# A change to a kernel

A Trainium2 kernel in raw Bass. Each change is traced through the code before it is run; then its result is given, and at the end why.

## The inputs

From the reference program:

~~~python
kernel_name = 'mk_seq_postln_d1_jaxref_r8_093476'
_drawn_inputs = setup_inputs
def setup_inputs(seed: int=0):
    np.random.seed(seed)
    _w = jnp.asarray
    def _L0_attn_setup():
        import jax, jax.numpy as jnp
        import numpy as np
        HIDDEN = 256
        HEADS = 16
        HEAD_DIM = HIDDEN // HEADS
        NEG = -10000000000.0
        key = jax.random.key(seed)
        k1, k2, k3 = jax.random.split(key, 3)
        x = jax.random.normal(k1, (2, 256, HIDDEN), dtype=jnp.float32)
        w_qkv = jax.random.normal(k2, (HIDDEN, 3 * HIDDEN), dtype=jnp.float32) / np.sqrt(HIDDEN)
        w_out = jax.random.normal(k3, (HIDDEN, HIDDEN), dtype=jnp.float32) / np.sqrt(HIDDEN)
        return {'x': x, 'w_qkv': w_qkv, 'w_out': w_out}
    _L0_attn_in = _L0_attn_setup()
    def _L0_ffn_setup():
        import jax, jax.numpy as jnp
        import numpy as np
        NUM_EXPERTS = 32
        TOP_K = 4
        HIDDEN = 256
        INTER = 96
        key = jax.random.key(seed)
        k1, k2, k3, k4 = jax.random.split(key, 4)
        hidden_states = jax.random.normal(k1, (4, 64, HIDDEN), dtype=jnp.float32)
        gate = jax.random.normal(k2, (HIDDEN, NUM_EXPERTS), dtype=jnp.float32) * 0.02
        gate_up_proj = jax.random.normal(k3, (NUM_EXPERTS, HIDDEN, 2 * INTER), dtype=jnp.float32) * 0.02
        down_proj = jax.random.normal(k4, (NUM_EXPERTS, INTER, HIDDEN), dtype=jnp.float32) * 0.02
        return {'hidden_states': hidden_states, 'gate': gate, 'gate_up_proj': gate_up_proj, 'down_proj': down_proj}
    _L0_ffn_in = _L0_ffn_setup()
    _d = {'L0_attn_x': _L0_attn_in['x'], 'L0_attn_w_qkv': _L0_attn_in['w_qkv'], 'L0_attn_w_out': _L0_attn_in['w_out'], 'L0_ffn_gate': _L0_ffn_in['gate'], 'L0_ffn_gate_up_proj': _L0_ffn_in['gate_up_proj'], 'L0_ffn_down_proj': _L0_ffn_in['down_proj']}
    _x0 = _d['L0_attn_x']
    _d['L0_attn_x'] = jax.random.normal(jax.random.fold_in(jax.random.key(seed), 1), (4, 512, 256), dtype=_x0.dtype)
    del _x0
    return _d
def setup_inputs(seed=0):
    import zlib
    import numpy as np
    out = dict(_drawn_inputs(seed))
    spreads = {}
    factors = {'L0_ffn_gate': 8.0, 'L0_ffn_gate_up_proj': 8.0, 'L0_ffn_down_proj': 8.0}
    for name, (base, spread) in spreads.items():
        noise = np.random.default_rng([zlib.crc32(name.encode()), seed]).standard_normal(out[name].shape)
        drawn = base * np.exp(spread * noise) if base else spread * noise
        out[name] = jnp.asarray(drawn.astype(out[name].dtype))
    for name, factor in factors.items():
        out[name] = (out[name] * factor).astype(out[name].dtype)
    return out
~~~

## The kernel

This version passes the check below. Parts that the changes do not touch are left out, as marked.

~~~python
from contextlib import ExitStack
import concourse.bass as bass
from concourse import mybir
ALU = mybir.AluOpType
ACT = mybir.ActivationFunctionType
AX = mybir.AxisListType
F32 = mybir.dt.float32
BF16 = mybir.dt.bfloat16
I32 = mybir.dt.int32
B, S, D = 4, 512, 256
H, HD = 16, 16
NE, FF = 32, 96
NT = B * S // 128
EPS = 1e-5
RG = 3
LAG = 4
NPT = 4
TOPK = 4
HALF = 64
CAP = B * S + 128
ROW = D + 4
NXG = 22
WROW = 4 * FF + D
PE_MASKED = 28
WEIGHTS = ((0, 3, 75), (3, 3, 80), (6, 3, 120), (9, 3, 125), (12, 3, 130), (15, 4, 142), (19, 3, 145), (22, 3, 160),
           (25, 3, 163), (28, 4, 165))
NY = 22
PADDING = 1 << 20
LN_EXP_SET = 6
PAIRS = 8 * B
SPLITS = ((0, 3, 0), (48, 2, 1), (80, 1, 2))
QUADS = PAIRS // 2
PV_TILES = [(0,), (1,), (3, 2)]
EARLY = -(-((B - 1) * S * TOPK - 127 * NE) // 128) // 2 * 2
TILES = EARLY + (B * S * TOPK // HALF + NE - 2 * EARLY) // 2
TOGETHER = 8
ROUNDS = TILES // 2
FILLS = 4
ACT_FILLS = 12
CONSTS = ("ones", "idf1", "idf", "mneg0", "mneg", "idb", "low", "ui1", "ui2", "ui", "iot", "jcol", "ds", "onef",
          "pad0", "pad", "xp0", "v1")
READY = {name: n + 1 for n, name in enumerate(CONSTS)}
MISC = ("xt", "qk", "v", "xg", "wot", "wog", "sendmax", "norm", "att", "proj", "place", "count", "ends", "table",
        "ecount", "eends", "etable")
def make_plan():
    plan = [("inputs",), ("x", 1)]
    rows, placed = [], set()
    agenda = []
    def put(slot, *units):
        agenda.extend((slot, u) for u in units)
        agenda.sort(key=lambda entry: entry[0])
# ... lines 52 to 82 left out
    def run_slot(slot, most):
        due = [entry for entry in agenda if entry[0] <= slot]
        for entry in due:
            if entry[1][0] in MISC:
                if not most:
                    continue
                most -= 1
            agenda.remove(entry)
            follow(slot, entry[1])
# ... lines 92 to 110 left out
    put(15, ("x", 2))
    put(50, ("x", 3))
    put(5, ("small",))
    put(24, ("wot",))
    put(27, ("wog",))
    for b in range(B):
        put(max(5 * (8 * b - 2) + 4, 14), ("xg", b))
# ... lines 118 to 147 left out
    plan += rows
    plan += [("early",)]
    plan += [("rows", B - 1, q, k) for q in range(2) for k in range(TOPK)]
    plan += [("fill", n) for n in range(ACT_FILLS, NE, FILLS)]
    plan += [("count",), ("ends",), ("table",)]
    plan += [("rows", B - 1, q, k) for q in range(2, 4) for k in range(TOPK)]
    return plan
class Steps:
    def __init__(self):
        self.n = 0
    def one(self):
        self.n += 1
        return 1
def build(nc, x, w_qkv, w_out, gate, gup, dwn, out):
    ctx = ExitStack()
    with ctx:
        def sb(name, shape, dt):
            return ctx.enter_context(nc.sbuf_tensor(name, shape, dt))
        def sem(name):
            return ctx.enter_context(nc.semaphore(name))
        base = (nc.sbuf_base + 63) // 64 * 64
# ... lines 169 to 171 left out
        def at(name, shape, dt):
            n = 2 if dt == BF16 else 4
            for d in shape[1:]:
                n *= d
            t = nc.alloc_sbuf_tensor_at(name, shape, dt, offset=place[0])
            place[0] += (n + 63) // 64 * 64
            assert place[0] <= base + region, (name, place[0] - base)
            return t
        X = sb("X", [128, NT, D], F32)
        GT = sb("GT", [128, 2, NE], F32)
        MX = sb("MX", [128, 4, 4, 4], F32)
        NM = sb("NM", [16, 2, 2, 128], BF16)
        ST = sb("ST", [128, NT, 6], F32)
        MV = sb("MV", [128, NT, 2], F32)
        RS = sb("RS", [128, NT], F32)
        RZ = sb("RZ", [128, NT], F32)
        VE = sb("VE", [128, NT], F32)
        idf = sb("idf", [128, 128], F32)
        idb = sb("idb", [128, 128], BF16)
        mneg = sb("mneg", [128, 2, 128], BF16)
        XL = sb("XL", [128, B, 4, NE], F32)
        CS = sb("CS", [128, NE], F32)
        WOT = sb("WOT", [128, 2, D], F32)
        XP = sb("XP", [128, 4, TOPK, ROW], F32)
        LG = sb("LG", [128, 4, NE], F32)
        T8 = sb("T8", [128, 4, 8], F32)
        IX = sb("IX", [128, 4, 8], mybir.dt.uint32)
        IE = sb("IE", [128, 16], F32)
        OH = sb("OH", [128, 16, NE], F32)
        MB = sb("MB", [128, NT, NE], BF16)
        POS = sb("POS", [128, 4, NE], F32)
        BASE = sb("BASE", [128, 2, NE], F32)
        RF = sb("RF", [128, 16], F32)
        RI = sb("RI", [128, 2, 16], I32)
        EW = sb("EW", [128, 2, 4, TOPK], F32)
        SW = sb("SW", [128, 2, 4], F32)
        DS = sb("DS", [128, NT * TOPK], I32)
        iot = sb("iot", [128, NE], F32)
        jcol = sb("jcol", [128, 1], F32)
        ones = sb("ones", [128, 128], BF16)
        low = sb("low", [128, 128], BF16)
        ui = sb("ui", [NE, 3 * NE], BF16)
        onef = sb("onef", [128, 128], F32)
        pad = sb("pad", [128, ROW], F32)
        NC = sb("NC", [NE, 1], F32)
        NI = sb("NI", [NE, 2], I32)
        NB = sb("NB", [NE, 128], BF16)
        EB = sb("EB", [NE, 128], BF16)
        EU = sb("EU", [NE, 3], F32)
        UB = sb("UB", [NE, 128], BF16)
        EN = POS[:, :, :].rearrange("p q n -> p (q n)")
        TF = sb("TF", [128, 8], F32)
        TI = WOT[0:2, 0, 0:2 * (TILES - EARLY)].bitcast(I32)
        ETI = WOT[0:2, 1, 0:EARLY].bitcast(I32)
        FI = sb("FI", [1, NE], I32)
        DM = sb("DM", [1, 1], F32)
        W = at("W", [128, NE * WROW], F32)
        w_end = place[0]
        place[0] = base + 6 * WROW * 4
        XT = at("XT", [128, 2, 2, S], F32)
        WQ = at("WQ", [128, 2, 3 * D], F32)
        PA = at("PA", [128, 2, 3, 512], BF16)
        RE = at("RE", [128, 2, 512], F32)
        QS, KS, V = [None] * RG, [None] * RG, [None] * 2
# ... lines 236 to 243 left out
        PT = at("PT", [128, NPT, 5, 512], F32)
        at_at = place[0]
        AT = at("AT", [128, 2, 512], F32)
        AN = at("AN", [128, 4, D], F32)
        WO = at("WO", [128, 2, D + NE], F32)
        RAW = at("RAW", [128, 2, 512], F32)
        SM = at("SM", [128, 2, 16], F32)
        place[0] = w_end
        XG = at("XG", [128, NXG, ROW], F32)
        XGT = at("XGT", [128, 2, 2, 2, 128], F32)
        SG = at("SG", [128, 2, FF], F32)
        HH = at("HH", [128, 4, FF], F32)
        HT = at("HT", [FF, 2, 2, 128], F32)
        Y = at("Y", [128, NY, D], F32)
        WG = at("WG", [128, 4, 4 * FF], F32)
        WD = at("WD", [128, 4, D], F32)
        assert place[0] <= at_at, "the buffers of the experts end before those of the last chain"
        place[0] = base
        YL = at("YL", [128, NT // 2, 2, TOPK, D], F32)
        DG = at("DG", [128, NT, 128], F32)
        assert place[0] <= w_end, "the diagonals end with the weights"
        PS = ctx.enter_context(nc.psum_tensor("PS", [128, 8, 512], F32))
        SC = nc.dram_tensor("scratch_qk", [2, B, 2, 3, HD, 8, S], BF16)
        XS = nc.dram_tensor("scratch_slots", [NE * CAP + 128, ROW], F32)
        YK = nc.dram_tensor("scratch_y", [B * S * TOPK, D], F32)
# ... lines 269 to 272 left out
        plan = make_plan()
# ... lines 274 to 290 left out
        consts = sem("consts")
# ... lines 292 to 302 left out
        pv_full, raw_out, sum_recip = sem("pv_full"), sem("raw_out"), sem("sum_recip")
        ln_var, ln_rs, ln_bias, ln_out = sem("ln_var"), sem("ln_rs"), sem("ln_bias"), sem("ln_out")
        top_diff, top_exp, top_mask = sem("top_diff"), sem("top_exp"), sem("top_mask")
        row_of, fill_at = sem("row_of"), sem("fill_at")
        xp_row, xp_drain, xp_weight, xp_index = (sem(n) for n in ("xp_row", "xp_drain", "xp_weight", "xp_index"))
        xs_out = [sem(f"xs_out{q}") for q in range(4)]
        fill_out = sem("fill_out")
        tile_at, early_at = sem("tile_at"), sem("early_at")
        dve_step, act_step, pool_step = sem("dve_step"), sem("act_step"), sem("pool_step")
        xg_in = [sem(f"xg_in{r}") for r in range(NXG)]
        xgt_full, xgt_out = sem("xgt_full"), sem("xgt_out")
        gu_full, sg_out, hh_out = sem("gu_full"), sem("sg_out"), sem("hh_out")
        ht_full, ht_out = sem("ht_full"), sem("ht_out")
        y_full, y_out = sem("y_full"), sem("y_out")
# ... lines 317 to 321 left out
        def full(u):
            k, n = bank[u]
            return misc_full[k], n + 1
        def free(u):
            k, n = bank[u]
            return misc_free[k], n + 1
        def wait_misc(e, u):
            k, n = bank[u]
            if n:
                e.wait_ge(misc_free[k], n)
        def wait_const(e, *names):
            e.wait_ge(consts, max(READY[n] for n in names))
        def wait_st_group(e, g):
            if g >= 0:
                e.wait_ge(st_full, 20 * (g + 1))
        def wait_pv(e, p):
            if p >= 0:
                e.wait_ge(pv_full, p // 2 + 1)
        def wait_rows(e, b, q):
            if b:
                e.wait_ge(xs_out[q], 64 * b)
        def wait_all_rows(e):
            for q in range(4):
                e.wait_ge(xs_out[q], 64 * B)
        def pair_scores(u, h0, whole, both, two):
            if u < 2:
                return [(h0 + u, whole, 0)]
            if u < 4:
                return [(h0 + u - 2, both, 0), (h0 + u - 2, 3 - whole, 384)]
            return [(h0, two, 0), (h0 + 1, two, 256)]
        row_starts = {lo: range(lo, min(lo + TOGETHER, end)) for first, end in ((0, EARLY), (EARLY, TILES))
                      for lo in range(first, end, TOGETHER)}
        def table_piece(row, half, tiles):
            table, at = (ETI, 0) if tiles[0] < EARLY else (TI, half * (TILES - EARLY) - EARLY)
            return table[row:row + 1, at + tiles[0]:at + tiles[-1] + 1]
        def rows_landed(j):
            return sum(16 if t < EARLY else 32 for t in range(j % NXG, j + 1, NXG))
        def row_values(engine, row, most=NE * CAP):
            return nc.values_load_multi_w_load_instructions(
                row, engines=[engine], min_val=0, max_val=most,
                skip_runtime_bounds_check_because="counts of rows and experts bound what the tables hold")[1]
        block = ctx.enter_context(nc.Block())
        @block.sync
        def _(e):
            slot = {}
            def load_tile(j):
                if j >= NXG:
                    e.wait_ge(yk_out[(j - NXG) % NY], 16 * ((j - NXG) // NY + 1))
                halves = 1 if j < EARLY else 2
                rows = 128 // halves
                for n in range(halves):
                    if j in row_starts:
                        slot.update(zip([(t, n) for t in row_starts[j]],
                                        row_values(mybir.EngineType.SP, table_piece(0, n, row_starts[j]))))
                    e.dma_start(XG[rows * n:rows * n + rows, j % NXG, :],
                                XS[bass.ds(slot[j, n], rows), :]).then_inc(xg_in[j % NXG], 16)
            for u in plan:
# ... lines 379 to 448 left out
                    wait_pv(e, PAIRS - 1)
                    for j in range(EARLY):
                        load_tile(j)
                elif kind == "fill":
                    n, = a
                    e.wait_ge(fill_at, 1)
                    wait_const(e, "pad")
                    for v in row_values(mybir.EngineType.SP, FI[0:1, n:n + FILLS]):
                        e.dma_start(XS[bass.ds(v, HALF), :], pad[0:HALF, :]).then_inc(fill_out, 16)
            e.wait_ge(tile_at, 3)
            e.wait_ge(spare_in, 16)
            e.wait_ge(fill_out, 16 * NE)
            wait_all_rows(e)
            for j in range(EARLY, TILES):
                load_tile(j)
            for r in range(NY):
                e.wait_ge(yk_out[r], 16 * len(range(r, TILES, NY)))
            for t in range(0, NT, 2):
                for q in range(2):
# ... lines 468 to 473 left out
        def _(e):
            def keep_busy(n):
                for _ in range(n):
                    e.matmul(PS[:, 0, :], idb[:, :], idb[:, :].unsqueeze(1).broadcast_to([128, 4, 128]), start=True,
                             stop=True)
            idle = {("norm", B - 1, 3): 3, ("att", B - 1, 1): 4, ("proj", B - 1, 0): 3, ("place", B - 1): 20,
                    ("ends",): 11, ("table",): 7}
            for u in plan:
# ... lines 482 to 648 left out
                elif kind == "ends":
                    wait_misc(e, u)
                    wait_const(e, "ui")
                    e.wait_ge(tile_at, 1)
                    e.matmul(PS[:, k, 0:3 * NE], NB[:, :], ui[:, :], start=True, stop=True)
                    e.matmul(PS[:, k, 3 * NE:4 * NE], UB[:, :], ui[:, NE:2 * NE], start=True,
                             stop=True).then_inc(done, 1)
                elif kind == "ecount":
                    wait_misc(e, u)
# ... lines 658 to 669 left out
                elif kind == "etable":
                    wait_misc(e, u)
                    e.wait_ge(early_at, 2)
                    e.transpose(PS[0:2, k, 0:128], TF[:, 4:6], idf[:, :]).then_inc(done, 1)
                elif kind == "table":
                    wait_misc(e, u)
                    e.wait_ge(tile_at, 2)
                    e.transpose(PS[0:2, k, 0:128], TF[:, 4:6], idf[:, :]).then_inc(done, 1)
            reg = {}
            def transpose_rows(r):
                if r:
                    e.wait_ge(xgt_out, r)
                for n in range(2):
                    j = 2 * r + n
                    e.wait_ge(xg_in[j % NXG], rows_landed(j))
                    for c in range(2):
                        at = D * n + 128 * c
                        t = e.transpose(PS[:, 0, at:at + 128], XG[:, j % NXG, 128 * c:128 * c + 128], idf[:, :])
                t.then_inc(xgt_full, 1)
            def load_experts(j):
                if j == EARLY:
                    e.wait_ge(tile_at, 3)
                reg.update(zip(row_starts[j], row_values(mybir.EngineType.PE, table_piece(1, 0, row_starts[j]),
                                                         (NE - 1) * WROW)))
# ... lines 694 to 711 left out
            def transpose_hidden(r):
                if r:
                    e.wait_ge(ht_out, r)
                for j in (2 * r, 2 * r + 1):
                    e.wait_ge(hh_out, j + 1)
                    t = e.transpose(PS[0:FF, 1, 128 * (j % 2):128 * (j % 2) + 128], HH[:, j % 4, :], idf[:, :])
                t.then_inc(ht_full, 1)
# ... lines 719 to 760 left out
        def _(e):
            step = Steps()
            def table_set():
                e.add_instruction(mybir.InstLoadActFuncSet(
                    name=nc.get_next_instruction_name(), engine=mybir.EngineType.Activation,
                    act_func_set_id=LN_EXP_SET, ins=[], outs=[]))
            def inverse_deviation(n, t, tiles):
                y = RS[:, t:t + tiles]
                e.wait_ge(ln_var, n)
                e.activation(y, VE[:, t:t + tiles], ACT.Ln).then_inc(act_step, step.one())
                e.wait_ge(act_step, step.n)
                e.activation(y, y, ACT.Exp, scale=-0.5).then_inc(ln_rs, 1)
            def scale_rows(n, t, tiles):
                e.wait_ge(ln_bias, n)
                for q in range(tiles):
                    e.activation(X[:, t + q, :], X[:, t + q, :], ACT.Identity, bias=RZ[:, t + q:t + q + 1],
                                 scale=RS[:, t + q:t + q + 1]).then_inc(ln_out, 1)
# ... lines 778 to 853 left out
            def silu(j):
                e.wait_ge(gu_full, j + 1)
                if j >= 2:
                    e.wait_ge(hh_out, j - 1)
                e.activation(SG[:, j % 2, :], PS[:, 4 + j % 4, 0:FF],
                             ACT.Silu).then_inc(sg_out, 1)
            def hidden_out(r):
                e.wait_ge(ht_full, r + 1)
                if r >= 2:
                    e.wait_ge(y_full, r - 1)
                e.activation(HT[:, r % 2, :, :].rearrange("p n t -> p (n t)"), PS[0:FF, 1, 0:256],
                             ACT.Copy).then_inc(ht_out, 1)
            def results_out(r):
                e.wait_ge(y_full, r + 1)
                for j in (2 * r, 2 * r + 1):
                    if j >= NY:
                        e.wait_ge(yk_out[j % NY], 16 * (j // NY))
                at = 2 * r % NY
                e.activation(Y[:, at:at + 2, :].rearrange("p n d -> p (n d)"), PS[:, 2 + r % 2, :],
                             ACT.Copy).then_inc(y_out, 1)
            reg = {}
            def copy_down(j):
                if j == EARLY:
                    e.wait_ge(tile_at, 3)
                if j in row_starts:
                    reg.update(zip(row_starts[j], row_values(mybir.EngineType.Activation,
                                                             table_piece(1, 1, row_starts[j]), (NE - 1) * WROW)))
                if j >= EARLY + 4:
                    e.wait_ge(y_full, j // 2 - 1)
                e.activation(WD[0:FF, j % 4, :], W[0:FF, bass.ds(reg[j] + 4 * FF, D)], ACT.Copy).then_inc(wd_out, 1)
            def fill(n):
                if n % FILLS == 0:
                    ends.update(zip(range(n, n + FILLS), row_values(mybir.EngineType.Activation, FI[0:1, n:n + FILLS])))
                e.dma_start(XS[bass.ds(ends[n], HALF), :], pad[0:HALF, :]).then_inc(fill_out, 16)
            ends = {}
            e.wait_ge(fill_at, 1)
            wait_const(e, "pad")
            for n in range(FILLS):
                fill(n)
            e.wait_ge(w_in, 48 * kinds["w"])
            for r in range(ROUNDS + 1):
                if r:
# ... lines 896 to 901 left out
                if EARLY <= 2 * r < TILES:
                    copy_down(2 * r)
                    copy_down(2 * r + 1)
                for n in range(FILLS + 2 * r, min(FILLS + 2 * r + 2, ACT_FILLS)):
                    fill(n)
            table_set()
            for t in range(0, NT + 2, 2):
                if t < NT:
# ... lines 910 to 913 left out
        def _(e):
            step = Steps()
            def variance(t, signal, value):
                e.wait_ge(signal, value)
                for q in range(2):
                    e.bn_stats(ST[:, t + q, :], X[:, t + q, :]).then_inc(dve_step, step.one())
                e.wait_ge(dve_step, step.n)
                for q in range(2):
                    e.bn_aggr(MV[:, t + q, :], ST[:, t + q, :]).then_inc(dve_step, step.one())
                e.wait_ge(dve_step, step.n)
                e.tensor_scalar(VE[:, t:t + 2], MV[:, t:t + 2, 1], EPS, None, ALU.add).then_inc(ln_var, 1)
# ... lines 925 to 936 left out
                                       op1=ALU.mult).then_inc(ln_bias, 1)
            weights_step, found = {}, {}
            wait_const(e, "iot")
            e.tensor_scalar(BASE[:, 1, :], iot[:, :], float(CAP), None, ALU.mult).then_inc(dve_step, step.one())
            base_step = step.n
            for u in plan:
                kind, a = u[0], u[1:]
# ... lines 944 to 963 left out
                elif kind == "max":
# ... lines 965 to 967 left out
                    M = MX[:, s % 4, :, :]
# ... lines 969 to 1077 left out
                elif kind == "slots":
                    b, = a
                    e.wait_ge(dve_step, step.n)
                    e.tensor_reduce(RF[:, :], OH[:, :, :], AX.X, ALU.add).then_inc(dve_step, step.one())
                    e.wait_ge(dve_step, step.n)
                    if b >= 2:
                        for q in range(4):
                            e.wait_ge(xs_out[q], 64 * (b - 1))
                    e.tensor_copy(RI[:, b % 2, :], RF[:, :]).then_inc(row_of, 1)
                    if b == B - 1:
                        e.tensor_copy(FI[:, :], BASE[0:1, (B - 1) % 2, :]).then_inc(fill_at, 1)
                elif kind == "rows" and a[2] == 0:
                    b, q, _ = a
                    tt = 4 * b + q
                    if q == 0:
                        e.wait_ge(top_exp, b + 1)
                        e.tensor_reduce(SW[:, b % 2, :], EW[:, b % 2, :, :], AX.X, ALU.add).then_inc(dve_step, step.one())
                        e.wait_ge(dve_step, step.n)
                        e.reciprocal(SW[:, b % 2, :], SW[:, b % 2, :]).then_inc(dve_step, step.one())
# ... lines 1097 to 1105 left out
                elif kind == "count":
# ... lines 1107 to 1110 left out
                                    ALU.logical_shift_right).then_inc(dve_step, step.one())
                    e.wait_ge(dve_step, step.n)
                    e.tensor_tensor(NC[:, 0:1], NI[:, 1:2], EU[:, 2:3], ALU.subtract).then_inc(dve_step, step.one())
                    e.wait_ge(dve_step, step.n)
                    wait_const(e, "ui")
                    e.tensor_scalar(NB[:, :], ones[0:NE, :], NC[:, 0:1], None, ALU.mult).then_inc(tile_at, 1)
                elif kind == "ends":
                    e.wait_ge(*full(u))
                    e.tensor_copy(EN[:, :], PS[:, k, 0:4 * NE]).then_inc(done, 1)
                    e.wait_ge(*free(u))
                    wait_const(e, "onef")
                    tiles, early = EN[:, NE:2 * NE], EN[:, 3 * NE:4 * NE]
                    for n, (ends, sum_of) in enumerate(((0, onef[:, 0:NE]), (0, tiles), (0, early), (2, early))):
                        e.scalar_tensor_tensor(out=OH[:, n, :], in0=EN[:, NE * ends:NE * ends + NE],
                                               scalar=jcol[:, 0:1], in1=sum_of, op0=ALU.is_le, op1=ALU.mult,
                                               accum_out=TF[:, n:n + 1]).then_inc(dve_step, step.one())
                    e.wait_ge(dve_step, step.n)
                    e.scalar_tensor_tensor(out=TF[:, 6:7], in0=jcol[:, :], scalar=TF[:, 1:2], in1=TF[:, 2:3],
                                           op0=ALU.subtract, op1=ALU.subtract).then_inc(dve_step, step.one())
                    e.tensor_scalar(TF[:, 7:8], TF[:, 0:1], float(NE), float(HALF), ALU.is_lt,
                                    ALU.mult).then_inc(dve_step, step.one())
                    e.wait_ge(dve_step, step.n)
                    e.scalar_tensor_tensor(out=TF[:, 6:7], in0=TF[:, 6:7], scalar=TF[:, 3:4], in1=TF[:, 7:8],
                                           op0=ALU.add, op1=ALU.mult).then_inc(dve_step, step.one())
                    e.wait_ge(dve_step, step.n)
                    e.scalar_tensor_tensor(out=TF[:, 4:5], in0=TF[:, 0:1], scalar=float(CAP), in1=TF[:, 6:7],
                                           op0=ALU.mult, op1=ALU.add).then_inc(dve_step, step.one())
                    e.tensor_scalar(TF[:, 5:6], TF[:, 0:1], float(NE - 1), float(WROW), ALU.min,
                                    ALU.mult).then_inc(tile_at, 1)
                elif kind == "ecount":
                    e.wait_ge(*full(u))
                    e.tensor_copy(NI[:, 0:1], PS[0:NE, k, 0:1]).then_inc(done, 1)
                    e.wait_ge(*free(u))
                    e.tensor_scalar(NI[:, 1:2], NI[:, 0:1], 7, None,
# ... lines 1145 to 1150 left out
                elif kind == "eends":
# ... lines 1152 to 1165 left out
                    for n, sum_of in enumerate((onef[:, 0:NE], EN[:, NE:2 * NE])):
                        e.scalar_tensor_tensor(out=OH[:, n, :], in0=EN[:, 0:NE], scalar=jcol[:, 0:1], in1=sum_of,
                                               op0=ALU.is_le, op1=ALU.mult,
                                               accum_out=TF[:, n:n + 1]).then_inc(dve_step, step.one())
                    e.wait_ge(dve_step, step.n)
                    e.scalar_tensor_tensor(out=TF[:, 2:3], in0=jcol[:, :], scalar=TF[:, 1:2], in1=onef[:, 0:1],
                                           op0=ALU.subtract, op1=ALU.mult).then_inc(dve_step, step.one())
                    e.tensor_scalar(TF[:, 3:4], TF[:, 0:1], float(CAP), None,
                                    ALU.mult).then_inc(dve_step, step.one())
                    e.wait_ge(dve_step, step.n)
                    e.scalar_tensor_tensor(out=TF[:, 4:5], in0=TF[:, 2:3], scalar=128.0, in1=TF[:, 3:4],
                                           op0=ALU.mult, op1=ALU.add).then_inc(dve_step, step.one())
                    e.tensor_scalar(TF[:, 5:6], TF[:, 0:1], float(NE - 1), float(WROW), ALU.min,
                                    ALU.mult).then_inc(early_at, 1)
                elif kind == "etable":
                    e.wait_ge(*full(u))
                    e.tensor_copy(ETI, PS[0:2, k, 0:EARLY]).then_inc(done, 1)
                elif kind == "table":
                    e.wait_ge(*full(u))
                    e.tensor_copy(TI.rearrange("p (n j) -> p j n", n=2), PS[0:2, k, 0:2 * (TILES - EARLY)]
                                  .rearrange("p (j n) -> p j n", n=2)).then_inc(tile_at, 1)
            def rows_out(r):
                e.wait_ge(xgt_full, r + 1)
                if r >= 2:
                    e.wait_ge(gu_full, 2 * r - 2)
                e.tensor_copy(XGT[:, r % 2, :, :, :].rearrange("p n c t -> p (n c t)"),
                              PS[:, 0, :]).then_inc(xgt_out, 1)
            def multiply(j):
                r = j // 2
                e.wait_ge(sg_out, j + 1)
                if r >= 2:
                    e.wait_ge(ht_full, r - 1)
                e.scalar_tensor_tensor(out=HH[:, j % 4, :], in0=PS[:, 4 + j % 4, FF:2 * FF],
                                       scalar=XG[:, j % NXG, D:D + 1], in1=SG[:, j % 2, :], op0=ALU.mult,
                                       op1=ALU.mult).then_inc(hh_out, 1)
            reg = {}
            def copy_up(j):
                if j == EARLY:
                    e.wait_ge(tile_at, 3)
                if j in row_starts:
                    reg.update(zip(row_starts[j], row_values(mybir.EngineType.DVE, table_piece(1, 1, row_starts[j]),
                                                             (NE - 1) * WROW)))
                if j >= EARLY + 4:
                    e.wait_ge(gu_full, j - 3)
                e.tensor_copy(WG[:, j % 4, :], W[:, bass.ds(reg[j], 4 * FF)]).then_inc(wg_out, 1)
            e.wait_ge(w_in, 48 * kinds["w"])
            rows_out(0)
            for r in range(ROUNDS):
                if r + 1 < ROUNDS:
                    rows_out(r + 1)
                multiply(2 * r)
                multiply(2 * r + 1)
                if EARLY <= 2 * r + 2 < TILES:
                    copy_up(2 * r + 2)
                    copy_up(2 * r + 3)
            e.wait_ge(y_full, ROUNDS)
            for t in range(NT):
                e.tensor_scalar(DG[:, t, :], idf[:, :], RS[:, t:t + 1], None, ALU.mult).then_inc(diag_out, 1)
            for t in range(0, NT + 2, 2):
                if t < NT:
# ... lines 1226 to 1235 left out
        def _(e):
            def wait_const_before(name):
                e.wait_ge(consts, READY[name])
# ... lines 1239 to 1254 left out
            e.affine_select(out=ui[:, 2 * NE:3 * NE], in_=ones[0:NE, 0:NE], compare_op=ALU.is_gt, fill=0.0, base=0,
                            pattern=[[1, NE]], channel_multiplier=-1).then_inc(consts, 1)
            e.iota(iot[:, :], pattern=[[1, NE]], base=0, channel_multiplier=0,
                   allow_small_or_imprecise_dtypes=True).then_inc(consts, 1)
            e.iota(jcol[:, :], pattern=[[0, 1]], base=0, channel_multiplier=1,
                   allow_small_or_imprecise_dtypes=True).then_inc(consts, 1)
            e.iota(DS[:, :], pattern=[[128 * TOPK, NT], [1, TOPK]], base=0,
                   channel_multiplier=TOPK).then_inc(consts, 1)
            e.memset(onef[:, :], 1.0).then_inc(consts, 1)
            e.memset(pad[:, :], 0.0).then_inc(consts, 1)
            wait_const_before("pad0")
            e.memset(pad[:, D + 1:D + 2].bitcast(I32), PADDING).then_inc(consts, 1)
            e.memset(XP[:, :, :, D + 2:ROW], 0.0).then_inc(consts, 1)
            e.memset(V[0][:, :, :, HD:2 * HD], 1.0)
            e.memset(V[1][:, :, :, HD:2 * HD], 1.0).then_inc(consts, 1)
            for u in plan:
# ... lines 1271 to 1283 left out
                elif kind == "rows":
# ... lines 1285 to 1297 left out
                    e.indirect_dma_start(
                        out=XS[:, :], out_offset=bass.IndirectOffsetOnAxis(
                            ap=RI[:, b % 2, TOPK * q + n:TOPK * q + n + 1], axis=0),
                        in_=XP[:, q, n, :], in_offset=None).then_inc(xs_out[q], 16)
            last_row = e.to_reg(B * S * TOPK - 1)
            for j in range(TILES):
                e.wait_ge(y_out, j // 2 + 1)
                e.indirect_dma_start(
                    out=YK[:, :], out_offset=bass.IndirectOffsetOnAxis(
                        ap=XG[:, j % NXG, D + 1:D + 2].bitcast(I32), axis=0),
                    in_=Y[:, j % NY, :], in_offset=None, bounds_check=last_row,
# ... lines 1309 to 1313 left out
_INS = ['L0_attn_x', 'L0_attn_w_qkv', 'L0_attn_w_out', 'L0_ffn_gate', 'L0_ffn_gate_up_proj', 'L0_ffn_down_proj']
def kernel(**inputs):
# ... lines 1316 to 1321 left out
    for name in _INS:
        a = _np.ascontiguousarray(inputs[name])
        arrays[f"in_{name}_dram"] = a
        args.append(nc.dram_tensor(f"in_{name}_dram", a.shape, _mybir.dt.from_np(a.dtype), kind="ExternalInput").ap())
    args.append(nc.dram_tensor("out_0_dram", (B, S, D), F32, kind="ExternalOutput").ap())
# ... lines 1327 to 1330 left out
~~~

## The check

Each version is built for the chip and then run in the instruction-level simulator with its race detector on. The run must end, and the outputs must be finite and agree with the reference within bounds. A version can fail by a data race, a semaphore race, a deadlock, NaN or inf, wrong values, a read of memory that it has not written, or a refusal by the build. The simulator fills memory that was never written with NaN and refuses most reads of bytes that still belong to an earlier tile.

## Change 1, to the kernel above

~~~diff
--- before.py
+++ after.py
@@ -17,7 +17,7 @@
 NPT = 4
 TOPK = 4
 HALF = 64
-CAP = B * S + 128
+CAP = B * S + HALF
 ROW = D + 4
 NXG = 22
 WROW = 4 * FF + D
@@ -35,9 +35,8 @@
 TILES = EARLY + (B * S * TOPK // HALF + NE - 2 * EARLY) // 2
 TOGETHER = 8
 ROUNDS = TILES // 2
-FILLS = 4
-ACT_FILLS = 12
-CONSTS = ("ones", "idf1", "idf", "mneg0", "mneg", "idb", "low", "ui1", "ui2", "ui", "iot", "jcol", "ds", "onef",
+LEADS = 2
+CONSTS = ("ones", "idf1", "idf", "mneg0", "mneg", "idb", "low", "ui1", "ui2", "ui", "iot", "jcol", "jnext", "ds", "onef",
           "pad0", "pad", "xp0", "v1")
 READY = {name: n + 1 for n, name in enumerate(CONSTS)}
 MISC = ("xt", "qk", "v", "xg", "wot", "wog", "sendmax", "norm", "att", "proj", "place", "count", "ends", "table",
@@ -111,6 +110,8 @@
     put(15, ("x", 2))
     put(50, ("x", 3))
     put(5, ("small",))
+    for n in range(0, NE, LEADS):
+        put(40 + 3 * n, ("lead", n))
     put(24, ("wot",))
     put(27, ("wog",))
     for b in range(B):
@@ -148,7 +149,6 @@
     plan += rows
     plan += [("early",)]
     plan += [("rows", B - 1, q, k) for q in range(2) for k in range(TOPK)]
-    plan += [("fill", n) for n in range(ACT_FILLS, NE, FILLS)]
     plan += [("count",), ("ends",), ("table",)]
     plan += [("rows", B - 1, q, k) for q in range(2, 4) for k in range(TOPK)]
     return plan
@@ -208,6 +208,7 @@
         DS = sb("DS", [128, NT * TOPK], I32)
         iot = sb("iot", [128, NE], F32)
         jcol = sb("jcol", [128, 1], F32)
+        jnext = sb("jnext", [128, 1], F32)
         ones = sb("ones", [128, 128], BF16)
         low = sb("low", [128, 128], BF16)
         ui = sb("ui", [NE, 3 * NE], BF16)
@@ -219,11 +220,12 @@
         EB = sb("EB", [NE, 128], BF16)
         EU = sb("EU", [NE, 3], F32)
         UB = sb("UB", [NE, 128], BF16)
-        EN = POS[:, :, :].rearrange("p q n -> p (q n)")
-        TF = sb("TF", [128, 8], F32)
+        SN = sb("SN", [NE, 1], F32)
+        SB = sb("SB", [NE, 128], BF16)
+        EN = OH[:, 8:13, :].rearrange("p q n -> p (q n)")
+        TF = sb("TF", [128, 10], F32)
         TI = WOT[0:2, 0, 0:2 * (TILES - EARLY)].bitcast(I32)
         ETI = WOT[0:2, 1, 0:EARLY].bitcast(I32)
-        FI = sb("FI", [1, NE], I32)
         DM = sb("DM", [1, 1], F32)
         W = at("W", [128, NE * WROW], F32)
         w_end = place[0]
@@ -303,10 +305,10 @@
         pv_full, raw_out, sum_recip = sem("pv_full"), sem("raw_out"), sem("sum_recip")
         ln_var, ln_rs, ln_bias, ln_out = sem("ln_var"), sem("ln_rs"), sem("ln_bias"), sem("ln_out")
         top_diff, top_exp, top_mask = sem("top_diff"), sem("top_exp"), sem("top_mask")
-        row_of, fill_at = sem("row_of"), sem("fill_at")
+        row_of = sem("row_of")
         xp_row, xp_drain, xp_weight, xp_index = (sem(n) for n in ("xp_row", "xp_drain", "xp_weight", "xp_index"))
         xs_out = [sem(f"xs_out{q}") for q in range(4)]
-        fill_out = sem("fill_out")
+        lead_in = sem("lead_in")
         tile_at, early_at = sem("tile_at"), sem("early_at")
         dve_step, act_step, pool_step = sem("dve_step"), sem("act_step"), sem("pool_step")
         xg_in = [sem(f"xg_in{r}") for r in range(NXG)]
@@ -449,15 +451,14 @@
                     wait_pv(e, PAIRS - 1)
                     for j in range(EARLY):
                         load_tile(j)
-                elif kind == "fill":
+                elif kind == "lead":
                     n, = a
-                    e.wait_ge(fill_at, 1)
                     wait_const(e, "pad")
-                    for v in row_values(mybir.EngineType.SP, FI[0:1, n:n + FILLS]):
-                        e.dma_start(XS[bass.ds(v, HALF), :], pad[0:HALF, :]).then_inc(fill_out, 16)
+                    e.dma_start(XS[n * CAP:(n + LEADS) * CAP, :].rearrange("(x c) w -> c x w", x=LEADS)[0:HALF],
+                                pad[0:HALF, :].unsqueeze(1).broadcast_to([HALF, LEADS, ROW])).then_inc(lead_in, 16)
             e.wait_ge(tile_at, 3)
             e.wait_ge(spare_in, 16)
-            e.wait_ge(fill_out, 16 * NE)
+            e.wait_ge(lead_in, 16 * NE // LEADS)
             wait_all_rows(e)
             for j in range(EARLY, TILES):
                 load_tile(j)
@@ -651,7 +652,8 @@
                     wait_const(e, "ui")
                     e.wait_ge(tile_at, 1)
                     e.matmul(PS[:, k, 0:3 * NE], NB[:, :], ui[:, :], start=True, stop=True)
-                    e.matmul(PS[:, k, 3 * NE:4 * NE], UB[:, :], ui[:, NE:2 * NE], start=True,
+                    e.matmul(PS[:, k, 3 * NE:4 * NE], UB[:, :], ui[:, NE:2 * NE], start=True, stop=True)
+                    e.matmul(PS[:, k, 4 * NE:5 * NE], SB[:, :], ui[:, NE:2 * NE], start=True,
                              stop=True).then_inc(done, 1)
                 elif kind == "ecount":
                     wait_misc(e, u)
@@ -881,15 +883,6 @@
                 if j >= EARLY + 4:
                     e.wait_ge(y_full, j // 2 - 1)
                 e.activation(WD[0:FF, j % 4, :], W[0:FF, bass.ds(reg[j] + 4 * FF, D)], ACT.Copy).then_inc(wd_out, 1)
-            def fill(n):
-                if n % FILLS == 0:
-                    ends.update(zip(range(n, n + FILLS), row_values(mybir.EngineType.Activation, FI[0:1, n:n + FILLS])))
-                e.dma_start(XS[bass.ds(ends[n], HALF), :], pad[0:HALF, :]).then_inc(fill_out, 16)
-            ends = {}
-            e.wait_ge(fill_at, 1)
-            wait_const(e, "pad")
-            for n in range(FILLS):
-                fill(n)
             e.wait_ge(w_in, 48 * kinds["w"])
             for r in range(ROUNDS + 1):
                 if r:
@@ -902,8 +895,6 @@
                 if EARLY <= 2 * r < TILES:
                     copy_down(2 * r)
                     copy_down(2 * r + 1)
-                for n in range(FILLS + 2 * r, min(FILLS + 2 * r + 2, ACT_FILLS)):
-                    fill(n)
             table_set()
             for t in range(0, NT + 2, 2):
                 if t < NT:
@@ -937,7 +928,7 @@
                                        op1=ALU.mult).then_inc(ln_bias, 1)
             weights_step, found = {}, {}
             wait_const(e, "iot")
-            e.tensor_scalar(BASE[:, 1, :], iot[:, :], float(CAP), None, ALU.mult).then_inc(dve_step, step.one())
+            e.tensor_scalar(BASE[:, 1, :], iot[:, :], float(CAP), float(HALF), ALU.mult, ALU.add).then_inc(dve_step, step.one())
             base_step = step.n
             for u in plan:
                 kind, a = u[0], u[1:]
@@ -1084,8 +1075,6 @@
                         for q in range(4):
                             e.wait_ge(xs_out[q], 64 * (b - 1))
                     e.tensor_copy(RI[:, b % 2, :], RF[:, :]).then_inc(row_of, 1)
-                    if b == B - 1:
-                        e.tensor_copy(FI[:, :], BASE[0:1, (B - 1) % 2, :]).then_inc(fill_at, 1)
                 elif kind == "rows" and a[2] == 0:
                     b, q, _ = a
                     tt = 4 * b + q
@@ -1111,30 +1100,41 @@
                                     ALU.logical_shift_right).then_inc(dve_step, step.one())
                     e.wait_ge(dve_step, step.n)
                     e.tensor_tensor(NC[:, 0:1], NI[:, 1:2], EU[:, 2:3], ALU.subtract).then_inc(dve_step, step.one())
+                    e.scalar_tensor_tensor(out=SN[:, :], in0=NI[:, 1:2], scalar=float(HALF), in1=NI[:, 0:1],
+                                           op0=ALU.mult, op1=ALU.subtract).then_inc(dve_step, step.one())
                     e.wait_ge(dve_step, step.n)
                     wait_const(e, "ui")
+                    e.tensor_scalar(SB[:, :], ones[0:NE, :], SN[:, 0:1], float(HALF - 1), ALU.mult,
+                                    ALU.add).then_inc(dve_step, step.one())
+                    e.wait_ge(dve_step, step.n)
                     e.tensor_scalar(NB[:, :], ones[0:NE, :], NC[:, 0:1], None, ALU.mult).then_inc(tile_at, 1)
                 elif kind == "ends":
                     e.wait_ge(*full(u))
-                    e.tensor_copy(EN[:, :], PS[:, k, 0:4 * NE]).then_inc(done, 1)
+                    e.tensor_copy(EN[:, :], PS[:, k, 0:5 * NE]).then_inc(done, 1)
                     e.wait_ge(*free(u))
-                    wait_const(e, "onef")
+                    wait_const(e, "jnext", "onef")
+                    short = EN[:, 4 * NE:5 * NE]
                     tiles, early = EN[:, NE:2 * NE], EN[:, 3 * NE:4 * NE]
                     for n, (ends, sum_of) in enumerate(((0, onef[:, 0:NE]), (0, tiles), (0, early), (2, early))):
                         e.scalar_tensor_tensor(out=OH[:, n, :], in0=EN[:, NE * ends:NE * ends + NE],
                                                scalar=jcol[:, 0:1], in1=sum_of, op0=ALU.is_le, op1=ALU.mult,
                                                accum_out=TF[:, n:n + 1]).then_inc(dve_step, step.one())
+                    e.scalar_tensor_tensor(out=OH[:, 4, :], in0=EN[:, 0:NE], scalar=jnext[:, 0:1], in1=short,
+                                           op0=ALU.is_equal, op1=ALU.mult,
+                                           accum_out=TF[:, 8:9]).then_inc(dve_step, step.one())
                     e.wait_ge(dve_step, step.n)
                     e.scalar_tensor_tensor(out=TF[:, 6:7], in0=jcol[:, :], scalar=TF[:, 1:2], in1=TF[:, 2:3],
                                            op0=ALU.subtract, op1=ALU.subtract).then_inc(dve_step, step.one())
+                    e.scalar_tensor_tensor(out=TF[:, 9:10], in0=TF[:, 0:1], scalar=float(CAP), in1=TF[:, 8:9],
+                                           op0=ALU.mult, op1=ALU.subtract).then_inc(dve_step, step.one())
                     e.tensor_scalar(TF[:, 7:8], TF[:, 0:1], float(NE), float(HALF), ALU.is_lt,
                                     ALU.mult).then_inc(dve_step, step.one())
                     e.wait_ge(dve_step, step.n)
                     e.scalar_tensor_tensor(out=TF[:, 6:7], in0=TF[:, 6:7], scalar=TF[:, 3:4], in1=TF[:, 7:8],
                                            op0=ALU.add, op1=ALU.mult).then_inc(dve_step, step.one())
-                    e.wait_ge(dve_step, step.n)
-                    e.scalar_tensor_tensor(out=TF[:, 4:5], in0=TF[:, 0:1], scalar=float(CAP), in1=TF[:, 6:7],
-                                           op0=ALU.mult, op1=ALU.add).then_inc(dve_step, step.one())
+                    e.tensor_tensor(TF[:, 9:10], TF[:, 9:10], TF[:, 7:8], ALU.add).then_inc(dve_step, step.one())
+                    e.wait_ge(dve_step, step.n)
+                    e.tensor_tensor(TF[:, 4:5], TF[:, 6:7], TF[:, 9:10], ALU.add).then_inc(dve_step, step.one())
                     e.tensor_scalar(TF[:, 5:6], TF[:, 0:1], float(NE - 1), float(WROW), ALU.min,
                                     ALU.mult).then_inc(tile_at, 1)
                 elif kind == "ecount":
@@ -1170,8 +1170,8 @@
                     e.wait_ge(dve_step, step.n)
                     e.scalar_tensor_tensor(out=TF[:, 2:3], in0=jcol[:, :], scalar=TF[:, 1:2], in1=onef[:, 0:1],
                                            op0=ALU.subtract, op1=ALU.mult).then_inc(dve_step, step.one())
-                    e.tensor_scalar(TF[:, 3:4], TF[:, 0:1], float(CAP), None,
-                                    ALU.mult).then_inc(dve_step, step.one())
+                    e.tensor_scalar(TF[:, 3:4], TF[:, 0:1], float(CAP), float(HALF), ALU.mult,
+                                    ALU.add).then_inc(dve_step, step.one())
                     e.wait_ge(dve_step, step.n)
                     e.scalar_tensor_tensor(out=TF[:, 4:5], in0=TF[:, 2:3], scalar=128.0, in1=TF[:, 3:4],
                                            op0=ALU.mult, op1=ALU.add).then_inc(dve_step, step.one())
@@ -1258,6 +1258,8 @@
                    allow_small_or_imprecise_dtypes=True).then_inc(consts, 1)
             e.iota(jcol[:, :], pattern=[[0, 1]], base=0, channel_multiplier=1,
                    allow_small_or_imprecise_dtypes=True).then_inc(consts, 1)
+            e.iota(jnext[:, :], pattern=[[0, 1]], base=1, channel_multiplier=1,
+                   allow_small_or_imprecise_dtypes=True).then_inc(consts, 1)
             e.iota(DS[:, :], pattern=[[128 * TOPK, NT], [1, TOPK]], base=0,
                    channel_multiplier=TOPK).then_inc(consts, 1)
             e.memset(onef[:, :], 1.0).then_inc(consts, 1)
~~~

### Trace

1. Hunks in order.
 - `CAP` goes from 2176 to 2112.
 - `FILLS` and `ACT_FILLS` are removed, and `LEADS = 2` and constant `jnext` are added.
 - `lead` units are put at slots 40 + 3n, and the `fill` units are removed.
 - New SBUF tensors are `jnext`, `SN` and `SB`. `TF` widens to 10 columns, `FI` is removed, and `EN` moves from `POS` to `OH[:, 8:13, :]`.
 - Semaphores `fill_at` and `fill_out` go, and `lead_in` arrives.
 - SP writes leading pads.
 - PE adds a matmul to columns 128:160 of the `ends` bank.
 - ACT loses its fills.
 - DVE changes the start of `BASE`, the `FI` copy, `count`, `ends` and `eends`.
 - Pool adds an iota.

2. Sizes. `EARLY`: 3·512·4 − 127·32 = 2080, rounded up over 128 gives 17, and made even gives 16. `TILES` = 16 + (128 + 32 − 32)/2 = 80. There are 2·64 = 128 late halves, one per `jcol` partition. An expert region now holds 64 leading pads plus at most 2048 rows, exactly 2112. Rows start at `iot * CAP + HALF`, so the last possible row is e·2112 + 2111 and no neighbour is touched.

3. Does the lead DMA have matching shapes? `XS[n*CAP:(n+LEADS)*CAP, :]` is [4224, 260]. The rearrange gives [2112, 2, 260], and `[0:HALF]` gives [64, 2, 260]. The source `pad[0:HALF, :].unsqueeze(1)` broadcasts to [64, 2, 260]. Dim 0 carries the partitions and the middle step is zero, which is legal for a source: the Trainium skill's DMA page says a source may repeat. For n = 0 the regions are experts 0 and 1; for n = 30 they are 30 and 31. No lead is missed.

4. Semaphore total. n runs 0, 2, …, 30, so there are 16 DMAs of 16 each, giving 256. The wait is `16 * NE // LEADS` = 256. Only the full total is awaited, so shared in-flight increments cannot satisfy it early. The printed waits on `fill_at` and `fill_out` all disappear with their increments.

5. Are leads read before that wait? Early tiles start at e·CAP + 64 + 128h, from `TF[:, 3:4]` with the new `float(HALF)`, so they read no lead. Late tiles follow the `lead_in` wait and `wait_all_rows`. The lead writes and row scatters occupy different rows.

6. Constants. `jnext` follows `jcol` in `CONSTS`, and its iota follows the iota of `jcol`, before `DS`. Its base is 1, so it holds j + 1. `wait_const(e, "jnext", "onef")` waits for the larger index, which is `onef`, and so covers both.

7. `count` arithmetic. `SN = 64*NI[1] − NI[0]`, then 63 is added in `SB`. The lines producing `NI[:, 0:1]` here are left out. The 63 is coherent if that value is count + 63, which is what a rounded-up shift by 6 requires. For count 70: NI0 = 133, NI1 = 2, SN = −5, SB = 58, which is 128 − 70. `SB` lies in 0..63, exact in BF16. The integer inputs are below 2^24.

8. Ordering in `count`. `NC` and `SN` are followed by a `dve_step` wait, and `SB` is followed by another before `NB` increments `tile_at`. PE waits `tile_at >= 1`, so `SB` has landed when its matmul loads it.

9. PE. The three matmuls write columns 0:96, 96:128 and 128:160 of one bank, each a complete group with `start=True`. The Trainium skill's PSUM page says such a start clears bits and leaves data, so earlier columns stay. 160 columns are 640 bytes, within a bank. `done` rides on the last matmul, and matmuls complete in program order.

10. Does `EN` inside `OH` collide? `ends` writes `OH` rows 0..4 while reading rows 8..12, which are disjoint. The earlier reader of the whole `OH`, the reduce in `slots`, is followed by a `dve_step` wait. `eends` already wrote `OH` rows 0 and 1, so sitting between the one-hot writes and that reduce would already have spoiled the passing version. Its copy lines are left out; the later printed slices need only 64 columns. `EN` has 160 columns and the copy takes `0:5 * NE`, also 160.

11. Formula in `ends`. `TF0` is the expert e, `TF6` becomes 64 times the half index h, and `TF7` is 64 for a real expert. `TF9` = e·CAP − short + 64. `TF4` is e·CAP + 64 + 64h, less short on the last half. For count 70 with no early tile, half 0 starts at 64 and half 1 starts at 64 + 64 − 58 = 70, reading ranks 6..69. For count 5, short is 59 and the half starts at 5: 59 leads plus five rows.

12. Could two experts match `is_equal` at one j? This needs an expert with `NC` = 0 sharing its predecessor's end. Then ceil(c/64) equals twice its early tiles. Since c is at least 128 times those tiles, c equals that exactly and its short is 0. The sum is right. For j past the last end, j + 1 exceeds every end, `TF8` and `TF7` are 0, and the start is 32·2112 = 67584, the spare rows. That equals the `most` limit.

13. Waits in `ends`. `TF9` is first written after `TF0` and `TF8` are awaited. The next wait precedes the update with `TF7`, and another precedes `TF4`. `TF5` increments `tile_at` behind `TF4` on the in-order DVE, so PE's transpose of columns 4:6 has its inputs.

14. Overlap of the last half. Ranks 6..63 of the 70-row expert are computed twice and scattered twice to `YK` at the same indices. This may occur inside one indirect DMA or across two that are in flight together, because Pool waits only on `y_out`. Does this change values? Row, weight and expert are the same, so both writers carry equal data. The Trainium skill says a repeated scatter index in a plain copy keeps one writer's data, harmless here. SP reads `YK` only after all `yk_out` totals. Still, two unordered writes to the same DRAM bytes are a race in form. Whether the detector resolves indirect addresses to that level is not settled by the printed lines. Equal bytes protect the result, not the ordering.

15. Plan. Slots 40..130 for `lead` lie below the 160 implied by 5·`PAIRS`. `follow` is left out, so how it appends the unit is unseen; `x` and `small` are plain units of the same sort. SBUF growth is about 144 bytes and the total cannot be formed.

16. Weighing. Addresses, totals, constants and waits agree, and equal ends resolve exactly. The riskiest new access is the overlapping read of `XS`. For values it is closed by `wait_all_rows` with `lead_in`. Its consequence, the repeated scatter into `YK`, is the one possible fault, a data race. Values are expected to match, so a pass is the forecast, with the race as main alternative.

Verdict before the run: it passes the check (chance of passing: 73 in 100).

### Result

The version failed with a data race.

~~~text
RaceCondition: Single-core race (core 0)
WRITE(scratch_y) without proper synchronization with prior op WRITE(scratch_y) that updates yk_out16 to 16, but this WRITE only waited on yk_out16 >= 0. Both are SDMA packets (numbered per (queue, engine) ring, over the whole run, in the order their producers registered them): prior is packet #80 on SWDGE queue 0 (qPoolDynamic) engine 9; current is packet #81 on SWDGE queue 0 (qPoolDynamic) engine 0: different SDMA engines of one queue, and nothing but a waited semaphore orders packets across engines. Remedy: wait the earlier DMA's semaphore before issuing the later one, or keep every packet o [cut]
Prior Instruction I-12096 :  PL DMACopy wait:S[y_out]>=9 out=[dt.float32@scratch_y_set:[[256, 8192], [1, 256]]] in=[dt.float32@Y_73_set+4096:[[5632, 128], [1, 256]], dt.int32@XG_68_set+4417:[[5720, 128], [1, 1]], R[Pool_val_8191_12061]] queue=qPoolDynamic mode=Copy oob_is_err=False cce_op=AluOpType.bypass single_packet=False ant_dge_precooked=False  update:S[yk_out16]+=16
Current Instruction I-12098 :  PL DMACopy wait:S[y_out]>=9 out=[dt.float32@scratch_y_set:[[256, 8192], [1, 256]]] in=[dt.float32@Y_73_set+4352:[[5632, 128], [1, 256]], dt.int32@XG_68_set+4677:[[5720, 128], [1, 1]], R[Pool_val_8191_12061]] queue=qPoolDynamic mode=Copy oob_is_err=False cce_op=AluOpType.bypass single_packet=False ant_dge_precooked=False  update:S[yk_out17]+=16
~~~

## Trying a fix

Step 14 found this fault. Prior I-12096 scatters tile 16 and current I-12098 tile 17, both after `y_out` 9; the latter waited only on `yk_out16 >= 0`. Ring packets 80 and 81 run on engines 9 and 0. The remedy text is cut.

~~~diff
--- before.py
+++ after.py
@@ -369,5 +369,5 @@
             def load_tile(j):
                 if j >= NXG:
-                    e.wait_ge(yk_out[(j - NXG) % NY], 16 * ((j - NXG) // NY + 1))
+                    e.wait_ge(yk_out[(j - NXG) % NY], rows_landed(j - NXG))
                 halves = 1 if j < EARLY else 2
                 rows = 128 // halves
@@ -464,5 +464,5 @@
                 load_tile(j)
             for r in range(NY):
-                e.wait_ge(yk_out[r], 16 * len(range(r, TILES, NY)))
+                e.wait_ge(yk_out[r], sum(16 if t < EARLY else 32 for t in range(r, TILES, NY)))
             for t in range(0, NT, 2):
                 for q in range(2):
@@ -870,5 +870,5 @@
                 for j in (2 * r, 2 * r + 1):
                     if j >= NY:
-                        e.wait_ge(yk_out[j % NY], 16 * (j // NY))
+                        e.wait_ge(yk_out[j % NY], rows_landed(j - NY))
                 at = 2 * r % NY
                 e.activation(Y[:, at:at + 2, :].rearrange("p n d -> p (n d)"), PS[:, 2 + r % 2, :],
@@ -1303,10 +1303,22 @@
                         in_=XP[:, q, n, :], in_offset=None).then_inc(xs_out[q], 16)
             last_row = e.to_reg(B * S * TOPK - 1)
-            for j in range(TILES):
+            scatters = [(j, 0, 128) for j in range(EARLY)]
+            for j in range(EARLY, TILES + 3):
+                if j < TILES:
+                    scatters.append((j, 0, HALF))
+                if j >= EARLY + 3:
+                    scatters.append((j - 3, HALF, 128))
+            for j, first, end in scatters:
                 e.wait_ge(y_out, j // 2 + 1)
+                if j == EARLY and first == 0:
+                    for t in range(EARLY):
+                        e.wait_ge(yk_out[t], 16)
+                if first:
+                    for t in (j, min(j + 1, TILES - 1)):
+                        e.wait_ge(yk_out[t % NY], rows_landed(t) - 16)
                 e.indirect_dma_start(
                     out=YK[:, :], out_offset=bass.IndirectOffsetOnAxis(
-                        ap=XG[:, j % NXG, D + 1:D + 2].bitcast(I32), axis=0),
-                    in_=Y[:, j % NY, :], in_offset=None, bounds_check=last_row,
+                        ap=XG[first:end, j % NXG, D + 1:D + 2].bitcast(I32), axis=0),
+                    in_=Y[first:end, j % NY, :], in_offset=None, bounds_check=last_row,
                     oob_is_err=False).then_inc(yk_out[j % NY], 16)
             for n in range(NT // 2):
~~~

Only neighbouring halves, or an early tile and a late half, can overlap. Early scatters finish first; each upper half waits for both neighbouring lower halves, so every repeated index is ordered and none repeats in one DMA. Late tiles now signal 32, and the printed waits follow. Risks: the left-out end of the call likely adds 16 to `yk_out[j % NY]`, the index operand starts at partition 64, and another fault may show. A pass is likelier than not. Chance of passing: 80 in 100.

The patched version was refused by the build.

~~~text
AssertionError: indirect_dma_start: the index AP on XG_68 can start at SBUF partition 64, but it must start at partition 0. The chip reads the indices correctly only from there. Put the indices in a tile or slice that starts at partition 0, such as idx[:n]. This check applies only to the index AP.
  line 1341, in kernel: build(nc, *args)
  line 1235, in build: @block.gpsimd
  line 1319, in _: e.indirect_dma_start(
~~~

### A second try, on top of the first

The run does not test the first cause: the race was never reached, because the patch itself was refused by the build. Its upper scatters take their indices from `XG[first:end, j % NXG, D + 1:D + 2]` with `first` = `HALF` = 64, whereas `indirect_dma_start` demands an index operand starting at partition 0. The message limits only that operand. The ordering is still needed, so the upper half has to be scattered from an index column that starts at partition 0 and drops the lower 64 rows. Once the lower scatter of a tile has completed, its indices are spent. Writing `PADDING` (1048576) over them puts them above `last_row` (8191), so a 128-row scatter then writes the upper rows alone. The write needs its own semaphore wait before the scatter reads it.

~~~diff
--- before.py
+++ after.py
@@ -309,5 +309,5 @@
         xp_row, xp_drain, xp_weight, xp_index = (sem(n) for n in ("xp_row", "xp_drain", "xp_weight", "xp_index"))
         xs_out = [sem(f"xs_out{q}") for q in range(4)]
-        lead_in = sem("lead_in")
+        lead_in, upper_at = sem("lead_in"), sem("upper_at")
         tile_at, early_at = sem("tile_at"), sem("early_at")
         dve_step, act_step, pool_step = sem("dve_step"), sem("act_step"), sem("pool_step")
@@ -1303,22 +1303,24 @@
                         in_=XP[:, q, n, :], in_offset=None).then_inc(xs_out[q], 16)
             last_row = e.to_reg(B * S * TOPK - 1)
-            scatters = [(j, 0, 128) for j in range(EARLY)]
+            scatters = [(j, False, 128) for j in range(EARLY)]
             for j in range(EARLY, TILES + 3):
                 if j < TILES:
-                    scatters.append((j, 0, HALF))
+                    scatters.append((j, False, HALF))
                 if j >= EARLY + 3:
-                    scatters.append((j - 3, HALF, 128))
-            for j, first, end in scatters:
+                    scatters.append((j - 3, True, 128))
+            for j, upper, end in scatters:
                 e.wait_ge(y_out, j // 2 + 1)
-                if j == EARLY and first == 0:
+                if j == EARLY and not upper:
                     for t in range(EARLY):
                         e.wait_ge(yk_out[t], 16)
-                if first:
+                if upper:
                     for t in (j, min(j + 1, TILES - 1)):
                         e.wait_ge(yk_out[t % NY], rows_landed(t) - 16)
+                    e.memset(XG[0:HALF, j % NXG, D + 1:D + 2].bitcast(I32), PADDING).then_inc(upper_at, 1)
+                    e.wait_ge(upper_at, j - EARLY + 1)
                 e.indirect_dma_start(
                     out=YK[:, :], out_offset=bass.IndirectOffsetOnAxis(
-                        ap=XG[first:end, j % NXG, D + 1:D + 2].bitcast(I32), axis=0),
-                    in_=Y[first:end, j % NY, :], in_offset=None, bounds_check=last_row,
+                        ap=XG[0:end, j % NXG, D + 1:D + 2].bitcast(I32), axis=0),
+                    in_=Y[0:end, j % NY, :], in_offset=None, bounds_check=last_row,
                     oob_is_err=False).then_inc(yk_out[j % NY], 16)
             for n in range(NT // 2):
~~~

All index operands now start at partition 0. The `PADDING` write follows the lower scatter's completion and precedes the upper scatter's read; the slot is reloaded only after both scatters. DVE reads column `D`, not `D + 1`. `upper_at` reaches 64 and one `yk_out` at most 128. No SBUF is added. Risks remain in the left-out end of the call, which likely adds 16, the semaphore total and any fault the build refusal hid. Chance of passing: 82 in 100.

The patched version passed the check.

The pass confirms that the race is gone and that padded index columns starting at partition 0 are accepted; the patched version was not run on a chip. It cures the fault by ordering every pair of scatters that could share an index: late tiles take two scatters, and all early scatters finish first, even where the indices of a run do not repeat. Those indices are known only at run time. The overlap of those scatters is given up. No hunk was tested alone. Both tries call the increment at the end of the call left out and only likely, but it is printed: their diffs show `oob_is_err=False).then_inc(yk_out[j % NY], 16)`, and the race message shows `S[yk_out16]+=16`.

## Why change 1 failed

The rule that decides is in the first message and on the Trainium skill's DMA page: nothing but a waited semaphore orders packets across engines. `y_out` orders a scatter after its data, not after the scatter of a neighbouring tile. Before the change the pads followed an expert's last row, so no real index repeated and no such order was needed.

On a chip, both writers carry the same row through the same expert, and output loads wait for every `yk_out` total. So probably only the checker objects (not run).

The trace in hindsight. Step 14 found the pair: it wrote that "two unordered writes to the same DRAM bytes are a race in form", and it named Pool's lone `y_out` wait. It left open whether the detector resolves indirect addresses, which the run answered, and step 16 wrongly turned that doubt into a forecast of a pass. The check as printed lists a data race as a failure without exempting equal data, so the finding should have ruled. The arithmetic of step 11 already showed a certain repeat for an expert with a partial last half and an earlier half, and late halves 1 and 2 fall in tiles 16 and 17.

Step 14 also missed that a last half may reach back into an early tile: with 130 rows and one early tile, the late half starts at rank 66. The patched version has to wait for the early scatters for that reason. Step 16 named the `XS` read as the riskiest access, closed by waits, although the `YK` scatter was the riskier one. The counts in steps 2 and 4 hold on recount: 80 tiles, 128 late halves, 256 for `lead_in`; so does 67584 in step 12 for the spare start.

To carry over. When a change lets tiles overlap so that rows are processed twice, follow their indices to every scatter: equal data excuses the value, but two DMAs that write one row with no order between them still fail the race check.
